# Storing the convolution filters from SBUF to DRAM in fewer, wider DMAs, with the completion counts rescaled

A Trainium2 kernel in raw Bass, reviewed for correctness before it was run.

## The reference

~~~python
import numpy as np
import jax
import jax.numpy as jnp
def _softmax(x, axis=-1):
    return jax.nn.softmax(x, axis=axis)
def _gelu(x):
    return jax.nn.gelu(x, approximate=True)
def _silu(x):
    return jax.nn.silu(x)
def _sigmoid(x):
    return jax.nn.sigmoid(x)
def _layernorm(x, axis=-1, eps=1e-05):
    m = jnp.mean(x, axis=axis, keepdims=True)
    v = jnp.var(x, axis=axis, keepdims=True)
    return (x - m) / jnp.sqrt(v + eps)
def _scatter_add(tgt, idx, src, axis=0):
    return tgt.at[idx].add(src)
def _segment_sum(src, seg, n):
    return jax.ops.segment_sum(src, seg, n)
kernel_name = 'mk_conv_preact_d4_conv_nchw2048_r4_1588b6'
def setup_inputs(seed: int=0):
    np.random.seed(seed)
    _w = jnp.asarray
    def _rec_inputs():
        import jax
        import jax.numpy as jnp
        _gk = jax.random.key(seed)
        x = -0.0003929 + 0.9999 * jax.random.normal(jax.random.fold_in(_gk, 1), (4, 512, 16, 32), jnp.float32)
        return x
    x = _rec_inputs()
    def _L0_conv_setup():
        import jax, jax.numpy as jnp
        import numpy as np
        B, T, H, DH = (4, 512, 16, 32)
        D = H * DH
        F = 1024
        E = 8
        TOP_K = 2
        key = jax.random.key(seed)
        ks = jax.random.split(key, 5)
        s_in = 1.0 / np.sqrt(D)
        s_f = 1.0 / np.sqrt(F)
        return {'stm': jax.random.normal(ks[0], (B, T, H, DH), dtype=jnp.float32), 'gate_w': jax.random.normal(ks[1], (E, D), dtype=jnp.float32) * s_in, 'w1': jax.random.normal(ks[2], (E, F, D), dtype=jnp.float32) * s_in, 'w2': jax.random.normal(ks[3], (E, D, F), dtype=jnp.float32) * s_f, 'w3': jax.random.normal(ks[4], (E, F, D), dtype=jnp.float32) * s_in}
    _L0_conv_all = _L0_conv_setup()
    _L0_conv_in = {k: v for k, v in _L0_conv_all.items() if k in ('gate_w', 'w1', 'w2', 'w3')}
    del _L0_conv_all
    def _L1_conv_setup():
        import jax, jax.numpy as jnp
        import numpy as np
        B, L, H, D = (4, 512, 16, 32)
        KERNEL_SIZES = (3, 7, 15)
        C = H * D
        def _causal_dwconv(x_flat, w):
            k = w.shape[-1]
            return jax.lax.conv_general_dilated(x_flat, w, window_strides=(1,), padding=[(k - 1, 0)], dimension_numbers=('NCH', 'OIH', 'NCH'), feature_group_count=x_flat.shape[1])
        key = jax.random.key(seed)
        k0, k1, k2, k3, k4 = jax.random.split(key, 5)
        x = jax.random.normal(k0, (B, L, H, D), dtype=jnp.float32)
        w3 = jax.random.normal(k1, (C, 1, 3), dtype=jnp.float32) * 0.02
        w7 = jax.random.normal(k2, (C, 1, 7), dtype=jnp.float32) * 0.02
        w15 = jax.random.normal(k3, (C, 1, 15), dtype=jnp.float32) * 0.02
        bound = 1.0 / np.sqrt(3 * D)
        w_mix = jax.random.uniform(k4, (D, 3 * D), dtype=jnp.float32, minval=-bound, maxval=bound)
        return {'x': x, 'w3': w3, 'w7': w7, 'w15': w15, 'w_mix': w_mix}
    _L1_conv_all = _L1_conv_setup()
    _L1_conv_in = {k: v for k, v in _L1_conv_all.items() if k in ('w3', 'w7', 'w15', 'w_mix')}
    del _L1_conv_all
    def _L2_conv_setup():
        import jax, jax.numpy as jnp
        import numpy as np
        B, L, H, D = (4, 512, 16, 32)
        KERNEL_SIZES = (3, 7, 15)
        C = H * D
        def _causal_dwconv(x_flat, w):
            k = w.shape[-1]
            return jax.lax.conv_general_dilated(x_flat, w, window_strides=(1,), padding=[(k - 1, 0)], dimension_numbers=('NCH', 'OIH', 'NCH'), feature_group_count=x_flat.shape[1])
        key = jax.random.key(seed)
        k0, k1, k2, k3, k4 = jax.random.split(key, 5)
        x = jax.random.normal(k0, (B, L, H, D), dtype=jnp.float32)
        w3 = jax.random.normal(k1, (C, 1, 3), dtype=jnp.float32) * 0.02
        w7 = jax.random.normal(k2, (C, 1, 7), dtype=jnp.float32) * 0.02
        w15 = jax.random.normal(k3, (C, 1, 15), dtype=jnp.float32) * 0.02
        bound = 1.0 / np.sqrt(3 * D)
        w_mix = jax.random.uniform(k4, (D, 3 * D), dtype=jnp.float32, minval=-bound, maxval=bound)
        return {'x': x, 'w3': w3, 'w7': w7, 'w15': w15, 'w_mix': w_mix}
    _L2_conv_all = _L2_conv_setup()
    _L2_conv_in = {k: v for k, v in _L2_conv_all.items() if k in ('w3', 'w7', 'w15', 'w_mix')}
    del _L2_conv_all
    def _L3_conv_setup():
        import jax, jax.numpy as jnp
        import numpy as np
        B, L, H, D = (4, 512, 16, 32)
        KERNEL_SIZES = (3, 7, 15)
        C = H * D
        def _causal_dwconv(x_flat, w):
            k = w.shape[-1]
            return jax.lax.conv_general_dilated(x_flat, w, window_strides=(1,), padding=[(k - 1, 0)], dimension_numbers=('NCH', 'OIH', 'NCH'), feature_group_count=x_flat.shape[1])
        key = jax.random.key(seed)
        k0, k1, k2, k3, k4 = jax.random.split(key, 5)
        x = jax.random.normal(k0, (B, L, H, D), dtype=jnp.float32)
        w3 = jax.random.normal(k1, (C, 1, 3), dtype=jnp.float32) * 0.02
        w7 = jax.random.normal(k2, (C, 1, 7), dtype=jnp.float32) * 0.02
        w15 = jax.random.normal(k3, (C, 1, 15), dtype=jnp.float32) * 0.02
        bound = 1.0 / np.sqrt(3 * D)
        w_mix = jax.random.uniform(k4, (D, 3 * D), dtype=jnp.float32, minval=-bound, maxval=bound)
        return {'x': x, 'w3': w3, 'w7': w7, 'w15': w15, 'w_mix': w_mix}
    _L3_conv_all = _L3_conv_setup()
    _L3_conv_in = {k: v for k, v in _L3_conv_all.items() if k in ('w3', 'w7', 'w15', 'w_mix')}
    del _L3_conv_all
    return {'x': x, 'L0_conv_gate_w': _L0_conv_in['gate_w'], 'L0_conv_w1': _L0_conv_in['w1'], 'L0_conv_w2': _L0_conv_in['w2'], 'L0_conv_w3': _L0_conv_in['w3'], 'L1_conv_w3': _L1_conv_in['w3'], 'L1_conv_w7': _L1_conv_in['w7'], 'L1_conv_w15': _L1_conv_in['w15'], 'L1_conv_w_mix': _L1_conv_in['w_mix'], 'L2_conv_w3': _L2_conv_in['w3'], 'L2_conv_w7': _L2_conv_in['w7'], 'L2_conv_w15': _L2_conv_in['w15'], 'L2_conv_w_mix': _L2_conv_in['w_mix'], 'L3_conv_w3': _L3_conv_in['w3'], 'L3_conv_w7': _L3_conv_in['w7'], 'L3_conv_w15': _L3_conv_in['w15'], 'L3_conv_w_mix': _L3_conv_in['w_mix']}
def reference(x, L0_conv_gate_w, L0_conv_w1, L0_conv_w2, L0_conv_w3, L1_conv_w3, L1_conv_w7, L1_conv_w15, L1_conv_w_mix, L2_conv_w3, L2_conv_w7, L2_conv_w15, L2_conv_w_mix, L3_conv_w3, L3_conv_w7, L3_conv_w15, L3_conv_w_mix):
    import jax
    import jax.numpy as jnp
    def _L0_conv_ref(stm, gate_w, w1, w2, w3):
        import jax, jax.numpy as jnp
        import numpy as np
        B, T, H, DH = (4, 512, 16, 32)
        D = H * DH
        F = 1024
        E = 8
        TOP_K = 2
        b, t, h, dh = stm.shape
        d = h * dh
        x = stm.reshape(b * t, d)
        logits = x @ gate_w.T
        top_logit, top_idx = jax.lax.top_k(logits, TOP_K)
        gw = jax.nn.softmax(top_logit.astype(jnp.float32), axis=1).astype(x.dtype)
        out = jnp.zeros_like(x)
        n_expert = w1.shape[0]
        for e in range(n_expert):
            we = jnp.sum(jnp.where(top_idx == e, gw, jnp.zeros_like(gw)), axis=1)
            gate = jax.nn.silu(x @ w1[e].T)
            up = x @ w3[e].T
            y = gate * up @ w2[e].T
            out = out + we[:, None] * y
        return out.reshape(b, t, h, dh)
    def _L1_conv_ref(x, w3, w7, w15, w_mix):
        import jax, jax.numpy as jnp
        import numpy as np
        B, L, H, D = (4, 512, 16, 32)
        KERNEL_SIZES = (3, 7, 15)
        C = H * D
        def _causal_dwconv(x_flat, w):
            k = w.shape[-1]
            return jax.lax.conv_general_dilated(x_flat, w, window_strides=(1,), padding=[(k - 1, 0)], dimension_numbers=('NCH', 'OIH', 'NCH'), feature_group_count=x_flat.shape[1])
        b, l, h, d = x.shape
        n_scales = 3
        x_flat = x.reshape(b, l, h * d).transpose(0, 2, 1)
        outs = [_causal_dwconv(x_flat, w) for w in (w3, w7, w15)]
        y = jnp.concatenate(outs, axis=1)
        y = y.reshape(b, h, n_scales * d, l).transpose(0, 3, 1, 2)
        return jnp.einsum('blhm,dm->blhd', y, w_mix)
    def _L2_conv_ref(x, w3, w7, w15, w_mix):
        import jax, jax.numpy as jnp
        import numpy as np
        B, L, H, D = (4, 512, 16, 32)
        KERNEL_SIZES = (3, 7, 15)
        C = H * D
        def _causal_dwconv(x_flat, w):
            k = w.shape[-1]
            return jax.lax.conv_general_dilated(x_flat, w, window_strides=(1,), padding=[(k - 1, 0)], dimension_numbers=('NCH', 'OIH', 'NCH'), feature_group_count=x_flat.shape[1])
        b, l, h, d = x.shape
        n_scales = 3
        x_flat = x.reshape(b, l, h * d).transpose(0, 2, 1)
        outs = [_causal_dwconv(x_flat, w) for w in (w3, w7, w15)]
        y = jnp.concatenate(outs, axis=1)
        y = y.reshape(b, h, n_scales * d, l).transpose(0, 3, 1, 2)
        return jnp.einsum('blhm,dm->blhd', y, w_mix)
    def _L3_conv_ref(x, w3, w7, w15, w_mix):
        import jax, jax.numpy as jnp
        import numpy as np
        B, L, H, D = (4, 512, 16, 32)
        KERNEL_SIZES = (3, 7, 15)
        C = H * D
        def _causal_dwconv(x_flat, w):
            k = w.shape[-1]
            return jax.lax.conv_general_dilated(x_flat, w, window_strides=(1,), padding=[(k - 1, 0)], dimension_numbers=('NCH', 'OIH', 'NCH'), feature_group_count=x_flat.shape[1])
        b, l, h, d = x.shape
        n_scales = 3
        x_flat = x.reshape(b, l, h * d).transpose(0, 2, 1)
        outs = [_causal_dwconv(x_flat, w) for w in (w3, w7, w15)]
        y = jnp.concatenate(outs, axis=1)
        y = y.reshape(b, h, n_scales * d, l).transpose(0, 3, 1, 2)
        return jnp.einsum('blhm,dm->blhd', y, w_mix)
    def _gn(v, G=32, eps=1e-05):
        B_, C_, H_, W_ = v.shape
        g = v.reshape(B_, G, C_ // G, H_, W_)
        m = jnp.mean(g, axis=(2, 3, 4), keepdims=True)
        s = jnp.var(g, axis=(2, 3, 4), keepdims=True)
        return ((g - m) / jnp.sqrt(s + eps)).reshape(v.shape)
    def _ln_c(v, eps=1e-06):
        m = jnp.mean(v, axis=1, keepdims=True)
        s = jnp.var(v, axis=1, keepdims=True)
        return (v - m) / jnp.sqrt(s + eps)
    def _ln_t(v, eps=1e-05):
        m = jnp.mean(v, axis=-1, keepdims=True)
        s = jnp.var(v, axis=-1, keepdims=True)
        return (v - m) / jnp.sqrt(s + eps)
    def _to_tokens(v):
        B_, C_, H_, W_ = v.shape
        return v.reshape(B_, C_, H_ * W_).transpose(0, 2, 1)
    def _from_tokens(t, like):
        B_, C_, H_, W_ = like.shape
        return t.transpose(0, 2, 1).reshape(B_, C_, H_, W_)
    x = x + _L0_conv_ref(_gn(x), L0_conv_gate_w, L0_conv_w1, L0_conv_w2, L0_conv_w3)
    x = x + _L1_conv_ref(_gn(x), L1_conv_w3, L1_conv_w7, L1_conv_w15, L1_conv_w_mix)
    x = x + _L2_conv_ref(_gn(x), L2_conv_w3, L2_conv_w7, L2_conv_w15, L2_conv_w_mix)
    x = x + _L3_conv_ref(_gn(x), L3_conv_w3, L3_conv_w7, L3_conv_w15, L3_conv_w_mix)
    return x
_drawn_inputs = setup_inputs
def setup_inputs(seed=0):
    import zlib
    import numpy as np
    out = dict(_drawn_inputs(seed))
    spreads = {}
    factors = {'L1_conv_w3': 5.098,
     'L1_conv_w7': 3.57,
     'L2_conv_w3': 5.104,
     'L2_conv_w7': 3.575,
     'L3_conv_w3': 5.106,
     'L3_conv_w7': 3.576}
    for name, (base, spread) in spreads.items():
        noise = np.random.default_rng([zlib.crc32(name.encode()), seed]).standard_normal(out[name].shape)
        drawn = base * np.exp(spread * noise) if base else spread * noise
        out[name] = jnp.asarray(drawn.astype(out[name].dtype))
    for name, factor in factors.items():
        out[name] = (out[name] * factor).astype(out[name].dtype)
    return out
~~~

## The kernel before

This version passed the check below.

Parts that the change does not touch are left out, as marked.

~~~python
import concourse.bass as bass
from concourse import mybir
from contextlib import ExitStack
P = 128
BATCH, SEQ, D, F, E = 4, 512, 512, 1024, 8
QUARTERS = SEQ // P
TILES = BATCH * QUARTERS
TOKENS = BATCH * SEQ
TOP_K = 2
KD = D // P
KF = F // P
GROUP = SEQ // 32
GROUP_LANES = GROUP // QUARTERS
EPS = 1e-5
MAX_BLOCKS = (TOP_K * TOKENS + E * (P - 1)) // P
STRIDE = 2
META = 4
ROW = D + META
LOW = -3.0e38
FREE = 1
LAYERS, HEADS, HD = 3, 16, 32
SCALES = (3, 7, 15)
GROUPS = D // HD
COLS = SEQ
SPAN = GROUP_LANES
SPANS = COLS // SPAN
GROUP_SIZE = GROUP * D
PAIR = 2
LEAD = 4
SCALE_AT = (0, (SCALES[0] + 8) * HD, (SCALES[0] + SCALES[1] + 16) * HD)
LAGS = (sum(SCALES) + 8 * len(SCALES)) * HD
CHUNKS_PER_LAYER = GROUPS * HD // P
CHUNKS = 2 * (E - 1)
FILTERS_FREE = 128
def windows(s):
    return (SCALES[s] + 1) // QUARTERS + 1
def head_units(h):
    return [divmod(3 * h + m, GROUPS) for m in range(3)]
def head_runs(h):
    runs, taken = [], 0
    for s, j in head_units(h):
        if runs and runs[-1][0] == s:
            runs[-1][2] += 1
        else:
            runs.append([s, j, 1, taken])
        taken += windows(s)
    return runs
def head_windows(h):
    return sum(windows(s) for s, _ in head_units(h))
HEAD_ORDER = (11, 12, 13, 14, 15, 10, 6, 7, 8, 9, 0, 1, 2, 3, 4, 5)
LAYER_ORDER = ([(h, pair) for pair in range(2) for h in (11, 12)] + [(h, None) for h in HEAD_ORDER[2:13]]
               + [(h, pair) for pair in range(2) for h in (3, 4, 5)])
LAYER_TASKS = len(LAYER_ORDER)
TAIL = LAYER_TASKS - 6
EARLY = 4
TASKS = [(l, h, pair) for l in range(LAYERS) for h, pair in LAYER_ORDER]
PIECES = [(j, pair) for pair in range(2) for j in range(1, 7)] + [(j, None) for j in (*range(7, GROUPS), 0)]
HALVES = 6
def same_batches(pair, other):
    return pair is None or other is None or pair == other
PIECE_OF = {(j, pair): max(i for i, (group, part) in enumerate(PIECES) if group == j and same_batches(part, pair))
            for j in range(GROUPS) for pair in (0, 1, None)}
def last_use(l, i):
    j, pair = PIECES[i]
    return max(n for n, (layer, h, part) in enumerate(TASKS)
               if layer == l and same_batches(part, pair) and any(group == j for _, group in head_units(h)))
RING = 52
HEAD_SEQUENCE = [(l, h) for l in range(LAYERS) for h in HEAD_ORDER]
RING_AT, RING_AFTER, RING_COUNT = [], [], []
for _i, (_l, _h) in enumerate(HEAD_SEQUENCE):
    _at = RING_AT[-1] + head_windows(HEAD_SEQUENCE[_i - 1][1]) if _i else 0
    if _at + head_windows(_h) > RING:
        _at = 0
    _old = [_n for _n in range(_i)
            if RING_AT[_n] < _at + head_windows(_h) and _at < RING_AT[_n] + head_windows(HEAD_SEQUENCE[_n][1])]
    RING_AT.append(_at)
    RING_AFTER.append(max((_n + 1 for _n, (_layer, _head, _) in enumerate(TASKS)
                           if _old and (_layer, _head) == HEAD_SEQUENCE[_old[-1]]), default=None))
    RING_COUNT.append((_l + 1) * QUARTERS * len(head_runs(_h)))
BANKS = 5
SCALED = 2
SQUARES = 5
SQUARE_AT = {h: n for hs in ((11, 12, 13, 14, 15), (6, 7, 8, 9, 10), (0, 1, 2, 3, 4), (5,)) for n, h in enumerate(hs)}
REDUCTIONS = ((6, range(11, 16), None), (11, range(6, 11), None), (14, range(0, 3), None),
              (16, range(3, 5), 0), (17, range(5, 6), 0), (19, range(3, 5), 1), (20, range(5, 6), 1))
PARTS = len(REDUCTIONS)
PART_END = (5, 7)
SQUARE_AFTER = {h: parts for hs, parts in (((11, 12, 13, 14, 15), 0), ((6, 7, 8, 9, 10), 1), ((0, 1, 2, 3, 4), 2), ((5,), 3))
                for h in hs}
LANE_STATS, LANE_CENTRED, LANE_VARIANCE, LANE_STEPS = 10, 13, 14, 15
STAT_FIRST, STAT_VARIANCE, STAT_STEPS = 4, 4, 5
TURNS = {(2, 1): (9,), (2, 2): (10, 11), (3, 1): (12, 13), (3, 2): (14, 15), (4, 1): (16,), (4, 2): (17, 18),
         (5, 1): (19,), (5, 2): (20, 21)}
STORES = ((7, 11, 16, range(BATCH)), (12, 6, 11, range(BATCH)), (18, 0, 6, range(PAIR)),
          (18, 0, 3, range(PAIR, BATCH)), (21, 3, 6, range(PAIR, BATCH)))
def build(nc, x, gate_wT, w13T, w2T, taps, mixT, out):
    f32, f32r, i32, u32 = mybir.dt.float32, mybir.dt.float32r, mybir.dt.int32, mybir.dt.uint32
    ALU, ACT, AX = mybir.AluOpType, mybir.ActivationFunctionType, mybir.AxisListType
    slots_x = nc.dram_tensor("slots_x", [(MAX_BLOCKS + 1 + E) * P, ROW], f32).ap()
    acc = nc.dram_tensor("acc", [TOKENS + P, D], f32).ap()
    filters = nc.dram_tensor("filters", [HD, CHUNKS * P // HD, 2, LAGS], f32).ap()
    with ExitStack() as ctx:
        def sb(name, shape):
            return ctx.enter_context(nc.sbuf_tensor(name, shape, f32))
        ident = sb("ident", [P, P])
        group_mean = sb("group_mean", [P, P])
        filters_out = ctx.enter_context(nc.semaphore("filters_out"))
        experts_part(nc, x, gate_wT, w13T, w2T, slots_x, acc, ident, group_mean, taps, mixT, filters, filters_out)
        conv_part(nc, acc, out, filters, filters_out, ident, group_mean)
def wait_apart(eng, semaphore, value, counter):
    eng.wait_ge(semaphore, value)
    eng.sem_inc(counter, 1)
def experts_part(nc, x, gate_wT, w13T, w2T, slots_x, acc, ident, group_mean, taps, mixT, filters, filters_out):
    f32, f32r, i32, u32 = mybir.dt.float32, mybir.dt.float32r, mybir.dt.int32, mybir.dt.uint32
    ALU, ACT, AX = mybir.AluOpType, mybir.ActivationFunctionType, mybir.AxisListType
    x_rows = x.rearrange("b (p q) h w -> b p q (h w)", q=QUARTERS)
    with ExitStack() as ctx:
        def sb(name, shape, dt=f32):
            return ctx.enter_context(nc.sbuf_tensor(name, shape, dt))
        def ps(name, shape):
            return ctx.enter_context(nc.psum_tensor(name, shape, f32))
        def sem(name):
            return ctx.enter_context(nc.semaphore(name))
# ... lines 124 to 144 left out
        late_rows = rows[:, :, :].rearrange("p i n -> p (i n)")
        filter_sb = late_rows[:, 0:4 * LAGS].rearrange("p (i s n) -> p i s n", i=2, s=2)
        taps_sb = late_rows[:, 4 * LAGS:4 * LAGS + CHUNKS * sum(SCALES)].rearrange("p (c k) -> p c k", c=CHUNKS)
        mix_at = 4 * LAGS + CHUNKS * sum(SCALES)
        mix_sb = late_rows[:, mix_at:mix_at + CHUNKS * 3 * HD].rearrange("p (c s d) -> p c s d", c=CHUNKS, s=3)
        gate_xT = early_w2.rearrange("p (s k n) -> p s k n", s=2, k=KD)
        place = early_w2.rearrange("p (g i s) -> p g i s", g=2, s=P)
# ... lines 152 to 242 left out
        def load_w13(eng, e, k):
            eng.dma_start(w13_raw[:, k], w13T[bass.ds(e, 1), k].rearrange("o p t n -> (o p) t n"))\
               .then_inc(w13_in[k], 16)
        def load_w2(eng, e, half):
            k = slice(half * KF // 2, (half + 1) * KF // 2)
            eng.dma_start(w2_raw[:, k], w2T[bass.ds(e, 1), :, k].rearrange("o p t n -> (o p) t n"))\
               .then_inc(w2_in[half], 16)
        def last_block_of(eng, e):
            return eng.value_load(table[0:1, bass.ds(e, 1)], min_val=0, max_val=MAX_BLOCKS - 1)
        def all_blocks(eng, new_expert, body, after_first):
            def one_expert(e, first):
                if not isinstance(e, int):
                    new_expert(e, first)
                body(e, first, True)
                after_first(e, first)
                last = last_block_of(eng, e)
                with eng.If(last > first):
                    with eng.Fori(first + 1, last + 1) as g:
                        body(e, g, False)
            one_expert(0, 0)
            with eng.Fori(1, E) as e:
                one_expert(e, last_block_of(eng, e - 1) + 1)
        @block.sync
        def _(sp):
            for b in range(BATCH):
                sp.dma_start(rows[:, b * QUARTERS:(b + 1) * QUARTERS, 0:D], x_rows[b]).then_inc(x_in[b], 16)
            for k in range(KD):
                load_w13(sp, 0, k)
            for half in range(2):
                sp.wait_ge(xT_done, half + 1)
                load_w2(sp, 0, half)
            sp.wait_ge(pads_in, 16 * (E + 1))
            sp.wait_ge(scattered, 16 * TOP_K * TILES)
            sp.wait_ge(xT_done, 3)
            sp.dma_start(taps_sb, taps).then_inc(taps_in, 16)
            sp.dma_start(mix_sb, mixT).then_inc(taps_in, 16)
            with sp.Fori(1, E) as e:
                for k in range(KD):
                    sp.wait_ge(w13_ok, (e - 1) * KD + k + 1)
                    if k >= 2:
                        sp.wait_ge(w13_in[k - 2], 16 * (e + 1))
                    load_w13(sp, e, k)
                for half in range(2):
                    sp.wait_ge(w2_ok, (e - 1) * 2 + half + 1)
                    sp.wait_ge(w13_in[KD - 2 + half], 16 * (e + 1))
                    load_w2(sp, e, half)
                for i in range(2):
                    sp.wait_ge(filter_ok, e * 2 + (i - 1))
                    for a in range(P // HD):
                        sp.dma_start(filters[:, bass.ds(e * 8 + (4 * i + a - 8), 1)].rearrange("r j s n -> r (j s n)"),
                                     filter_sb[a * HD:(a + 1) * HD, i].rearrange("r s n -> r (s n)")).then_inc(filters_out, 16)
        @block.gpsimd
        def _(pool):
            steps = [0]
            def step(ins):
                steps[0] += 1
                ins.then_inc(pool_step, 1)
                pool.wait_ge(pool_step, steps[0])
            step(nc.gpsimd.memset(ident[:, :], 0.0))
            step(nc.gpsimd.affine_select(out=ident[:, :], in_=ident[:, :], compare_op=ALU.not_equal, fill=1.0,
                                         base=0, pattern=[[-1, P]], channel_multiplier=1))
            step(nc.gpsimd.memset(group_mean[:, :], 1.0 / GROUP_LANES))
            blocks = group_mean[:, :].rearrange("p (a c) -> p a c", c=GROUP_LANES)
            step(nc.gpsimd.affine_select(out=blocks, in_=blocks, compare_op=ALU.is_ge, fill=0.0, base=0,
                                         pattern=[[-GROUP_LANES, P // GROUP_LANES], [0, GROUP_LANES]],
                                         channel_multiplier=1))
            step(nc.gpsimd.affine_select(out=blocks, in_=blocks, compare_op=ALU.is_ge, fill=0.0,
                                         base=GROUP_LANES - 1,
                                         pattern=[[GROUP_LANES, P // GROUP_LANES], [0, GROUP_LANES]],
                                         channel_multiplier=-1))
            nc.gpsimd.memset(ones, 1.0).then_inc(consts, 1)
            step(nc.gpsimd.memset(from_here, 1.0))
            step(nc.gpsimd.affine_select(out=from_here, in_=from_here, compare_op=ALU.is_ge, fill=0.0,
                                         base=0, pattern=[[-1, P]], channel_multiplier=1))
            step(nc.gpsimd.memset(pad_row, 0.0))
            step(nc.gpsimd.memset(pad_row[:, D + 1:D + 2], -1.0))
            step(nc.gpsimd.iota(pad_id[:, :], pattern=[[0, 1]], base=TOKENS, channel_multiplier=1))
            step(nc.gpsimd.tensor_copy(pad_row[:, D:D + 1].bitcast(i32), pad_id[:, :]))
            step(nc.gpsimd.iota(ids[:, :].rearrange("p (b q) -> p b q", q=QUARTERS),
                                pattern=[[SEQ, BATCH], [1, QUARTERS]], base=0, channel_multiplier=QUARTERS))
            step(nc.gpsimd.iota(rev[:, :], pattern=[[-1, E]], base=E, channel_multiplier=0,
                                allow_small_or_imprecise_dtypes=True))
            step(nc.gpsimd.iota(thresholds[:, :], pattern=[[P, TILES]], base=0, channel_multiplier=0,
                                allow_small_or_imprecise_dtypes=True))
            step(nc.gpsimd.memset(thresholds[:, 0:1], -1.0))
            step(nc.gpsimd.iota(slot_row, pattern=[[1, P]], base=0, channel_multiplier=0,
                                allow_small_or_imprecise_dtypes=True))
            step(nc.gpsimd.iota(my_slot[:, :], pattern=[[0, 1]], base=0, channel_multiplier=1,
                                allow_small_or_imprecise_dtypes=True))
            step(nc.gpsimd.iota(spare[:, :], pattern=[[P, E]], base=(MAX_BLOCKS + 1) * P, channel_multiplier=1,
                                allow_small_or_imprecise_dtypes=True))
            step(nc.gpsimd.memset(restart[:, :, :], 1.0))
            nc.gpsimd.memset(restart[:, :, 0:1], 0.0).then_inc(consts, 1)
            pool.wait_ge(w13_in[KD - 1], 16)
            pool.dma_start(acc[0:TOKENS, :].rearrange("(p a) n -> p (a n)", p=P),
                           x.rearrange("b (p a) h w -> (b p) (a h w)", a=TOKENS // P)).then_inc(acc_ready, 16)
            pool.dma_start(acc[TOKENS:TOKENS + P, :], pad_row[:, 0:D]).then_inc(acc_ready, 16)
            pool.wait_ge(running_ready, 1)
            behind_group = running[:, 0, STRIDE - 1:TILES:STRIDE]
# ... lines 342 to 351 left out
            for j in range(TOP_K):
                for i in range(TILES):
                    pool.indirect_dma_start(
                        out=slots_x[:, :], out_offset=bass.IndirectOffsetOnAxis(slot_id[:, j, i:i + 1].bitcast(u32), 0),
                        in_=rows[:, i, :], in_offset=None).then_inc(scattered, 16)
            def pad(e):
                pool.indirect_dma_start(
                    out=slots_x[:, :], out_offset=bass.IndirectOffsetOnAxis(pad_slot_id[:, e:e + 1].bitcast(u32), 0),
                    in_=pad_row, in_offset=None).then_inc(pads_in, 16)
            pool.wait_ge(pad_slots_ready, 1)
# ... lines 362 to 370 left out
            pool.dma_start(block_row[:, :], slots_x[3 * P:4 * P, 0:D]).then_inc(row_in, 16)
            nc.gpsimd.memset(filter_sb, 0.0).then_inc(filter_zero, 1)
            pool.wait_ge(acc_ready, 32)
            def add_block(g):
                wait_apart(pool, y_ok, g + 1 + FREE, passed)
                pool.indirect_dma_start(
                    out=acc[:, :], out_offset=bass.IndirectOffsetOnAxis(meta[:, 0:1].bitcast(u32), 0),
                    in_=y_row[:, 0:D], in_offset=None, compute_op=ALU.add).then_inc(added, 16)
                wait_apart(pool, added, 16 * (g + 1), passed)
            def weigh_block(g):
                pool.dma_start(meta[:, :], slots_x[bass.ds(g * P, P), D:ROW]).then_inc(meta_in, 16)
                wait_apart(pool, meta_in, 16 * (g + 1), passed)
                nc.gpsimd.tensor_scalar(weight[:, :], meta[:, 1:2], my_slot[:, :], meta[:, 3:4],
# ... lines 384 to 389 left out
            def body(e, g, first):
                if isinstance(g, int):
                    return
                with pool.If(g > 2):
                    pool.wait_ge(xT_done, g + 1)
                    pool.dma_start(block_row[:, :], slots_x[bass.ds((g + 1) * P, P), 0:D]).then_inc(row_in, 16)
                with pool.If(g > 1):
                    add_block(g - 2)
# ... lines 398 to 405 left out
        def _(act):
# ... lines 407 to 443 left out
            def after_first(e, g0):
                split_w2(e, g0)
                if not isinstance(e, int):
                    for i in range(2):
                        act.wait_ge(product_ok, e * 2 + (i - 1))
                        nc.scalar.activation(filter_sb[:, i, 0].bitcast(f32r), filter_sb[:, i, 1], ACT.Copy).then_inc(filter_hi_ok, 1)
            def xT_high(g):
                act.wait_ge(xT_done, g + 1)
# ... lines 452 to 479 left out
        def _(dve):
# ... lines 481 to 504 left out
            def normalise(b):
# ... lines 506 to 508 left out
                nc.vector.tensor_scalar(r, r, gmv[:, b, 0:1], rstd[:, b, 2:3], ALU.subtract, ALU.mult).then_inc(normed, 1)
            dve.sem_inc(filters_out, FILTERS_FREE)
            for b in range(BATCH):
                lane_statistics(b)
# ... lines 513 to 550 left out
            step(nc.vector.tensor_tensor(running[:, :, :], running[:, :, :], nblocks[:, 3, :, None].to_broadcast([P, E, TILES]), ALU.add))
            dve.sem_inc(running_ready, 1)
            step(nc.vector.tensor_tensor(slot[:, :, :], running[:, :, :].rearrange("p e i -> p i e"),
                                         hT_ps[:, 0, :].rearrange("p (i e) -> p i e", e=E), ALU.subtract))
            step(nc.vector.tensor_tensor(both_slots, slot[:, None, :, :].to_broadcast([P, TOP_K, TILES, E]), both_picks, ALU.mult))
            step(nc.vector.tensor_reduce(best[:, 6:8, :], both_slots, axis=AX.X, op=ALU.add))
            count(nc.vector.tensor_copy(slot_id[:, :, :], best[:, 6:8, :]))
            count(nc.vector.tensor_copy(rows[:, :, D + 1], best[:, 6, :]))
            flush()
            dve.sem_inc(rows_ready, 1)
            def find_places(g, slots):
                nc.vector.tensor_tensor(place[:, g], slot_row[:, None, :].to_broadcast([P, TILES, P]),
                                        slots[:, :, None].to_broadcast([P, TILES, P]), ALU.is_equal).then_inc(place_ok, 1)
            step(nc.vector.tensor_tensor(best[:, 4, :], best[:, 6, :], best[:, 7, :], ALU.min))
            find_places(0, best[:, 4, :])
            def block_1_and_pads():
                step(nc.vector.tensor_scalar(best[:, 0:2, :], best[:, 6:8, :], float(P), -LOW, ALU.is_lt, ALU.mult))
                step(nc.vector.tensor_tensor(best[:, 0:2, :], best[:, 0:2, :], best[:, 6:8, :], ALU.add))
                step(nc.vector.tensor_tensor(best[:, 2, :], best[:, 0, :], best[:, 1, :], ALU.min))
                step(nc.vector.tensor_scalar(best[:, 2, :], best[:, 2, :], float(P), None, ALU.subtract))
                find_places(1, best[:, 2, :])
                behind, beyond, shift = (pad_slot[:, n, 0:E] for n in range(3))
                step(nc.vector.tensor_scalar(behind, running[:, :, TILES - 1], my_slot[:, :], None, ALU.add))
                step(nc.vector.scalar_tensor_tensor(beyond, nblocks[:, 1, :], float(P), behind, ALU.mult, ALU.is_le))
                step(nc.vector.tensor_tensor(shift, spare[:, :], behind, ALU.subtract))
                step(nc.vector.tensor_tensor(shift, shift, beyond, ALU.mult))
                step(nc.vector.tensor_tensor(behind, behind, shift, ALU.add))
                step(nc.vector.tensor_scalar(pad_slot[:, 0, E:E + 1], nblocks[:, 1, E - 1:E], float(P), my_slot[:, :], ALU.mult, ALU.add))
                nc.vector.tensor_copy(pad_slot_id[:, :], pad_slot[:, 0, :]).then_inc(pad_slots_ready, 1)
            def split_w13(e, g0, chunks=range(KD)):
                for k in chunks:
                    dve.wait_ge(w13_hi_ok, KD * e + (k + 1))
                    nc.vector.tensor_tensor(w13_lo[:, k], w13_raw[:, k], w13_hi[:, k].bitcast(f32),
                                            ALU.subtract).then_inc(w13_ok, 1)
            def split_w2(e, g0):
                for half in range(2):
                    dve.wait_ge(w2_hi_ok, 2 * e + (half + 1))
                    k = slice(half * KF // 2, (half + 1) * KF // 2)
                    nc.vector.tensor_tensor(w2_lo[:, k], w2_raw[:, k], w2_hi[:, k].bitcast(f32),
                                            ALU.subtract).then_inc(w2_ok, 1)
            def after_first(e, g0):
                split_w2(e, g0)
                if isinstance(e, int):
                    dve.wait_ge(taps_in, 32)
                    dve.wait_ge(filter_zero, 1)
                    return
                for i in range(2):
                    c = bass.ds(e * 2 + (i - 2), 1)
                    dve.wait_ge(filters_out, e * 128 + (64 * i - 64))
                    tap = 0
                    for s, k in enumerate(SCALES):
                        at = SCALE_AT[s] + (QUARTERS - 1) * HD
                        last = nc.vector.tensor_tensor(
                            filter_sb[:, i, 1, at:at + k * HD].rearrange("p (k d) -> p k d", d=HD),
                            taps_sb[:, c, tap:tap + k].rearrange("p o k -> p (o k)")[:, :, None].to_broadcast([P, k, HD]),
                            mix_sb[:, c, s, :].to_broadcast([P, k, HD]), ALU.mult)
                        tap += k
                    last.then_inc(product_ok, 1)
                for i in range(2):
                    dve.wait_ge(filter_hi_ok, e * 2 + (i - 1))
                    nc.vector.tensor_tensor(filter_sb[:, i, 1].bitcast(f32r), filter_sb[:, i, 1], filter_sb[:, i, 0],
                                            ALU.subtract).then_inc(filter_ok, 1)
            def xT_low(g):
                dve.wait_ge(xT_hi_ok, g + 1)
                nc.vector.tensor_tensor(xT_lo[:, :, :].rearrange("p a n -> p (a n)"), xT_ps[:, :],
                                        xT_hi[:, :, :].rearrange("p a n -> p (a n)").bitcast(f32), ALU.subtract).then_inc(xT_ok, 1)
            def hT_low(g):
                dve.wait_ge(hT_hi_ok, g + 1)
                nc.vector.tensor_tensor(hT_lo[:, :, :], hT_ps[:, :, :], hT_hi[:, :, :].bitcast(f32),
                                        ALU.subtract).then_inc(hT_ok, 1)
            def body(e, g, first):
                if not isinstance(g, int):
                    hT_low(g - 1)
                dve.wait_ge(silu_ok, g + 1)
                if not isinstance(g, int):
                    dve.wait_ge(hT_done, g)
                nc.vector.tensor_tensor(hidden[:, :].rearrange("p (a n) -> p a n", a=2),
                                        silu[:, :].rearrange("p (a n) -> p a n", a=2), up_ps[:, :, :],
                                        ALU.mult).then_inc(hidden_ok, 1)
                xT_low(g + 1)
            split_w13(0, 0, range(KD // 2))
            block_1_and_pads()
            xT_low(0)
            split_w13(0, 0, range(KD // 2, KD))
            all_blocks(dve, split_w13, body, after_first)
            hT_low(last_block_of(dve, E - 1))
        @block.tensor
        def _(pe):
            pe.sem_inc(down_done, FREE)
            pe.wait_ge(pool_step, 5)
            def group_means(b):
                pe.wait_ge(averaged, b + 1)
                nc.tensor.matmul(up_ps[:, 0, 2 * b:2 * b + 2], group_mean[:, :], mv[:, b, :], start=True, stop=True).then_inc(stat_ps, 1)
            def group_deviation(b):
                pe.wait_ge(centred, b + 1)
                nc.tensor.matmul(up_ps[:, 1, b:b + 1], group_mean[:, :], dev[:, b, 1:2], start=True, stop=True).then_inc(stat_ps, 1)
            def transpose_batch(b):
# ... lines 648 to 760 left out
def conv_part(nc, acc, out, filters, filters_out, ident, group_mean):
    f32, f32r = mybir.dt.float32, mybir.dt.float32r
    ALU, ACT, AX = mybir.AluOpType, mybir.ActivationFunctionType, mybir.AxisListType
    acc_rows = acc[0:TOKENS, :].rearrange("(b p q) n -> b p q n", p=P, q=QUARTERS)
    out_rows = out.rearrange("b (p q) h w -> b p q (h w)", q=QUARTERS)
    filter_rows = filters.rearrange("r j s n -> r (j s) n")
    with ExitStack() as ctx:
        def sb(name, shape, dt=f32):
            return ctx.enter_context(nc.sbuf_tensor(name, shape, dt))
        def ps(name, shape):
            return ctx.enter_context(nc.psum_tensor(name, shape, f32))
        def sem(name):
            return ctx.enter_context(nc.semaphore(name))
# ... lines 774 to 809 left out
        normed = sem("normed_c")
        high_ok = sem("high_ok")
        low_ok = sem("low_ok")
        head_done = sem("head_done")
        summed = sem("summed")
        squared = sem("squared")
        reduced = sem("reduced")
        totalled = sem("totalled")
        stat_step = sem("stat_step")
        rooted = sem("rooted_c")
        offset_ok = sem("offset_ok")
        restored = sem("restored")
        unturned = sem("unturned")
        placed = sem("placed")
        stored = sem("stored")
        block = ctx.enter_context(nc.Block(name="convolutions"))
        def columns(pair):
            return slice(0, COLS) if pair is None else slice(pair * COLS // 2, (pair + 1) * COLS // 2)
        def spans(pair):
            return slice(0, SPANS) if pair is None else slice(pair * SPANS // 2, (pair + 1) * SPANS // 2)
        def batches(pair):
            return range(BATCH) if pair is None else range(PAIR * pair, PAIR * (pair + 1))
        def over_spans(t, pair):
            n = SPANS if pair is None else SPANS // 2
            return t[:, spans(pair), None].to_broadcast([P, n, SPAN])
        def by_span(t):
            return t.rearrange("p (g f) -> p g f", f=SPAN)
        def split_of(j, part, pair):
            bs = batches(pair)
            return split[:, j, part, bs.start:bs.stop, LEAD:LEAD + P]
        def by_batch(t):
            return t.rearrange("p (b n) -> p b n", n=P)
        @block.sync
        def _(sp):
            def load_rows(b):
                sp.dma_start(rowed[:, b], acc_rows[b]).then_inc(rows_in[b], 16)
            def load_filters(i):
                l, h = HEAD_SEQUENCE[i]
                if RING_AFTER[i] is not None:
                    sp.wait_ge(head_done, RING_AFTER[i])
                for s, j0, n, taken in head_runs(h):
                    at, width = (RING_AT[i] + taken) * 2 * P, windows(s) * P
                    for q in range(QUARTERS):
                        begin = SCALE_AT[s] + (QUARTERS - 1 - q) * HD
                        sp.dma_start(ring[HD * q:HD * (q + 1), at:at + 2 * n * width].bitcast(f32).rearrange("r (a n) -> r a n", n=width),
                                     filter_rows[:, 2 * (l * GROUPS + j0):2 * (l * GROUPS + j0 + n), begin:begin + width]).then_inc(ring_in[h], 16)
            load_rows(0)
            load_rows(1)
            sp.wait_ge(filters_out, FILTERS_FREE + 64 * CHUNKS)
            load_filters(0)
            load_rows(2)
            load_rows(3)
            for i in range(1, len(HEAD_SEQUENCE)):
                load_filters(i)
            stores = 0
            for tasks, first, end, bs in STORES:
                sp.wait_ge(placed, tasks)
                for b in bs:
                    sp.dma_start(out_rows[b, :, :, first * HD:end * HD], rowed[:, b, :, first * HD:end * HD]).then_inc(stored, 16)
                    stores += 1
            sp.wait_ge(stored, 16 * stores)
        @block.gpsimd
        def _(pool):
            nc.gpsimd.memset(whole[:, :], 1.0 / GROUP_SIZE).then_inc(zeroed, 1)
            nc.gpsimd.memset(split[:, :, :, :, 0:LEAD].bitcast(f32), 0.0).then_inc(zeroed, 1)
            last = LAYERS - 1
            pool.wait_ge(offset_ok, 2)
            for i, (j, pair) in enumerate(PIECES):
                pool.wait_ge(centred, (last - 1) * len(PIECES) + i + 1)
                nc.gpsimd.tensor_tensor(by_span(stream[:, j, columns(pair)]), by_span(stream[:, j, columns(pair)]),
                                        over_spans(offset, pair), ALU.add).then_inc(restored, 1)
        @block.scalar
        def _(act):
            def lane_roots(pair):
                act.wait_ge(lane_step, LANE_STEPS * pair + LANE_VARIANCE)
                nc.scalar.activation(lane_std[:, :], lane_var[:, :], ACT.Sqrt).then_inc(lane_root, 1)
            def take_stream(i):
                j, pair = PIECES[i]
                act.wait_ge(turned, i + 1)
                nc.scalar.activation(stream[:, j, columns(pair)], turn_ps[i % 2][:, columns(pair)], ACT.Copy).then_inc(streamed, 1)
            def high(l, i):
                j, pair = PIECES[i]
                n = l * len(PIECES) + i
                if l:
                    act.wait_ge(head_done, last_use(l - 1, i) + 1)
                act.wait_ge(normed, n + 1)
                nc.scalar.activation(split_of(j, 0, pair), by_batch(scaled[n % SCALED][:, columns(pair)]), ACT.Copy).then_inc(high_ok, 1)
            def square(n):
                l, h, pair = TASKS[n]
                act.wait_ge(summed, n + 1)
                if l or SQUARE_AFTER[h]:
                    act.wait_ge(reduced, 2 * (PARTS * l + SQUARE_AFTER[h]))
                nc.scalar.activation(squares[:, SQUARE_AT[h], columns(pair)], stream[:, h, columns(pair)], ACT.Square).then_inc(squared, 1)
            def root(l, pair):
                act.wait_ge(stat_step, STAT_FIRST + STAT_STEPS * (2 * (l - 1) + pair) + STAT_VARIANCE)
                nc.scalar.activation(std[:, spans(pair)], var[:, spans(pair)], ACT.Sqrt).then_inc(rooted, 1)
            def place(n):
# ... lines 907 to 909 left out
                bs = batches(pair)
                nc.scalar.activation(rowed[:, bs.start:bs.stop, :, h * HD:(h + 1) * HD].rearrange("p b q d -> p (b q) d"),
                                     turn_ps[k % 2][:, columns(pair)].rearrange("p (m d) -> p m d", d=HD), ACT.Copy).then_inc(placed, 1)
            lane_roots(0)
            take_stream(0)
# ... lines 915 to 943 left out
        def _(dve):
            def lane_steps(pair):
# ... lines 946 to 960 left out
                for b in range(PAIR):
                    at = (PAIR * pair + b) * P
                    nc.vector.tensor_scalar(stream[:, :, at:at + P].rearrange("p j (q d) -> p j q d", d=HD),
                                            rowed[:, PAIR * pair + b].rearrange("p q (j d) -> p j q d", d=HD),
                                            group[:, b, 0:1], None, ALU.subtract).then_inc(first_ok, 1)
                dve.wait_ge(lane_stat, 2 * pair + 2)
# ... lines 967 to 1061 left out
            for l in range(1, LAYERS):
                base = (l - 1) * LAYER_TASKS
                part = PARTS * (l - 1)
                for k in range(EARLY, TAIL):
                    add(base + k)
                    for r, (end, heads, pair) in enumerate(REDUCTIONS):
                        if end == k:
                            reduce(part + r, base + k, heads, pair)
                add(base + TAIL)
                add(base + TAIL + 1)
                reduce(part + 3, base + TAIL + 1, range(3, 5), 0)
                add(base + TAIL + 2)
                reduce(part + 4, base + TAIL + 2, range(5, 6), 0)
                add(base + TAIL + 3)
                stats_begin(l, 0)
# ... lines 1077 to 1082 left out
                low(l, 1)
                reduce(part + 5, base + TAIL + 4, range(3, 5), 1)
                low(l, 2)
                add(base + TAIL + 5)
                reduce(part + 6, base + TAIL + 5, range(5, 6), 1)
                norm(l, 3)
                norm(l, 4)
# ... lines 1090 to 1107 left out
        def _(pe):
# ... lines 1109 to 1130 left out
            def unturn(n):
# ... lines 1132 to 1138 left out
                last.then_inc(unturned, 1)
            def total(l, part):
                end, heads, pair = REDUCTIONS[part]
                r = PARTS * (l - 1) + part
                pe.wait_ge(reduced, 2 * (r + 1))
                if part == PART_END[0]:
                    pe.wait_ge(stat_step, STAT_FIRST + STAT_STEPS * 2 * (l - 1) + STAT_VARIANCE - 1)
                if part == 0:
                    pe.wait_ge(stat_step, STAT_FIRST + STAT_STEPS * 2 * (l - 1))
                nc.tensor.matmul(stat_ps[:, 0, :, spans(pair)], whole[:, :], partial[r % 2][:, :, spans(pair)],
                                 start=(part == 0), stop=(part == PARTS - 1), skip_group_check=True).then_inc(totalled, 1)
            def head(n):
                l, h, pair = TASKS[n]
# ... lines 1152 to 1159 left out
                for u, (s, j) in enumerate(units):
# ... lines 1161 to 1163 left out
                    for a in range(windows(s)):
                        kernel_hi, kernel_lo = (ring[:, (2 * at + part * windows(s) + a) * P:(2 * at + part * windows(s) + a + 1) * P]
                                                for part in range(2))
                        x_hi, x_lo = (split[:, j, part, bs.start:bs.stop, LEAD - a:LEAD - a + P] for part in range(2))
                        if a == 0:
                            pe.wait_ge(high_ok, piece)
# ... lines 1170 to 1176 left out
            def between(n, u):
# ... lines 1178 to 1187 left out
                if l < LAYERS - 1 and u == 1:
                    for part, task in ((0, 9), (1, 14), (2, 17), (3, 18)):
                        if k == task:
                            total(l + 1, part)
                if l < LAYERS - 1 and u == 2 and k == 18:
                    total(l + 1, 4)
# ... lines 1194 to 1213 left out
_OUT = (BATCH, SEQ, 16, 32)
def kernel(**inputs):
# ... lines 1216 to 1222 left out
    gate_wT = a["L0_conv_gate_w"].T.reshape(KD, P, E).transpose(1, 0, 2)
    taps = np.zeros((P, CHUNKS, sum(SCALES)), np.float32)
    mixT = np.zeros((P, CHUNKS, len(SCALES), HD), np.float32)
    for l in range(LAYERS):
        mix = a[f"L{l + 1}_conv_w_mix"]
        for j in range(GROUPS):
            c, lanes = l * CHUNKS_PER_LAYER + j // 4, slice(j % 4 * HD, (j % 4 + 1) * HD)
            for s, k in enumerate(SCALES):
                m = (GROUPS * s + j) % 3
                begin = sum(SCALES[:s])
                taps[lanes, c, begin:begin + k] = a[f"L{l + 1}_conv_w{k}"][j * HD:(j + 1) * HD, 0, ::-1]
                mixT[lanes, c, s, :] = mix[:, m * HD:(m + 1) * HD].T
    arrays = {"x": a["x"], "gate_wT": gate_wT, "w13T": w13T, "w2T": w2T, "taps": taps, "mixT": mixT}
    arrays = {f"in_{k}": np.ascontiguousarray(v) for k, v in arrays.items()}
    nc = bacc.Bacc("TRN2", target_bir_lowering=False, num_devices=1)
    args = [nc.dram_tensor(k, v.shape, mybir.dt.from_np(v.dtype), kind="ExternalInput").ap() for k, v in arrays.items()]
    out = nc.dram_tensor("out", _OUT, mybir.dt.float32, kind="ExternalOutput").ap()
# ... lines 1240 to 1242 left out
~~~

## The change

During experts 1 to 7 the kernel builds two 128-lane chunks of convolution filter per expert and stores their high and low parts in the DRAM tensor `filters`. The change replaces four 32-partition stores per chunk with two 128-partition stores, one for the high part and one for the low. The DRAM side is permuted to `a r n`, so that partition `a * 32 + r` lands in row `r` of group `a`. Counts on `filters_out` drop from 64 to 32 per chunk, and each store now first waits until at most two earlier ones are outstanding.

~~~diff
--- before.py
+++ after.py
@@ -30,9 +30,9 @@
 SCALE_AT = (0, (SCALES[0] + 8) * HD, (SCALES[0] + SCALES[1] + 16) * HD)
 LAGS = (sum(SCALES) + 8 * len(SCALES)) * HD
 CHUNKS_PER_LAYER = GROUPS * HD // P
 CHUNKS = 2 * (E - 1)
-FILTERS_FREE = 128
+FILTERS_FREE = 64
 def windows(s):
     return (SCALES[s] + 1) // QUARTERS + 1
 def head_units(h):
     return [divmod(3 * h + m, GROUPS) for m in range(3)]
@@ -287,11 +287,12 @@
                     sp.wait_ge(w13_in[KD - 2 + half], 16 * (e + 1))
                     load_w2(sp, e, half)
                 for i in range(2):
                     sp.wait_ge(filter_ok, e * 2 + (i - 1))
-                    for a in range(P // HD):
-                        sp.dma_start(filters[:, bass.ds(e * 8 + (4 * i + a - 8), 1)].rearrange("r j s n -> r (j s n)"),
-                                     filter_sb[a * HD:(a + 1) * HD, i].rearrange("r s n -> r (s n)")).then_inc(filters_out, 16)
+                    for part in range(2):
+                        sp.wait_ge(filters_out, e * 64 + (32 * i + 16 * part - 32))
+                        sp.dma_start(filters[:, bass.ds(e * 8 + (4 * i - 8), P // HD), part].rearrange("r a n -> a r n"),
+                                     filter_sb[:, i, part]).then_inc(filters_out, 16)
         @block.gpsimd
         def _(pool):
             steps = [0]
             def step(ins):
@@ -595,9 +596,9 @@
                     dve.wait_ge(filter_zero, 1)
                     return
                 for i in range(2):
                     c = bass.ds(e * 2 + (i - 2), 1)
-                    dve.wait_ge(filters_out, e * 128 + (64 * i - 64))
+                    dve.wait_ge(filters_out, e * 64 + (32 * i - 32))
                     tap = 0
                     for s, k in enumerate(SCALES):
                         at = SCALE_AT[s] + (QUARTERS - 1) * HD
                         last = nc.vector.tensor_tensor(
@@ -854,9 +855,9 @@
                         sp.dma_start(ring[HD * q:HD * (q + 1), at:at + 2 * n * width].bitcast(f32).rearrange("r (a n) -> r a n", n=width),
                                      filter_rows[:, 2 * (l * GROUPS + j0):2 * (l * GROUPS + j0 + n), begin:begin + width]).then_inc(ring_in[h], 16)
             load_rows(0)
             load_rows(1)
-            sp.wait_ge(filters_out, FILTERS_FREE + 64 * CHUNKS)
+            sp.wait_ge(filters_out, FILTERS_FREE + 32 * CHUNKS)
             load_filters(0)
             load_rows(2)
             load_rows(3)
             for i in range(1, len(HEAD_SEQUENCE)):
~~~

## The check

The check is the build for the chip, then a run in the instruction-level simulator with its race detector on. The run must end, and the outputs must be finite and agree with the reference within bounds. The ways it can end:

A. it passes
B. a data race: two accesses to the same memory (SBUF, PSUM or DRAM) that nothing orders, a PSUM bank conflict among them
C. a semaphore race: a wait that different increments can meet, or an increment or clear that is not ordered with a wait and can change what the wait sees
D. deadlock or hang: instructions wait on each other for ever, whether the build finds the cycle, the simulator stops, or the run times out
E. NaN or inf turns up in an output or on the way
F. wrong values: finite, but they differ from the reference by more than the check allows
G. a read of memory that was never written or still holds another tile's data, or an access out of bounds
H. the build refuses the kernel: no space, an operand or instruction that the hardware rules do not allow, or a check of the builder such as low-precision accumulation
I. the chip stops the program with an error

## The review, before the run

**Operand shapes of the new store (least trusted).** `filters` is [32, 56, 2, 1568]. Indexing with `bass.ds(..., P // HD), part` gives [32, 4, 1568], and `"r a n -> a r n"` makes it [4, 32, 1568]. The source `filter_sb[:, i, part]` is [128, 1568].

Element counts agree (200,704 each) and so does the walking order: source partition `a * 32 + r` pairs with destination (a, r). Every other `dma_start` shown gives both sides one shape, so a builder that demands equal shapes would refuse this one.

The Trainium skill's DMA page chooses the engine count from each side's slowest dimension separately, which fits two differently split patterns. Here 4 and 128 allow four engines: slow, but legal.

If the builder instead split the source into 4 × 32, a later SBUF dimension would step partitions. The same page says such a pattern mis-addresses. As written, the source keeps all 128 partitions in dim 0 and the blocking is on the DRAM side.

**Indices.** The group start is `e * 8 + 4 * i - 8`. It is 0 at e=1, i=0, and 52 at e=7, i=1, so the last slice ends at 56, the size of the dimension. Old group `e*8 + 4*i + a - 8` equals the new start plus a. `part` selects high or low on both sides, as the reader's `(j s)` order expects.

**Counts on `filters_out`.** It starts at `FILTERS_FREE` = 64. Each trip adds 2 × 2 × 16 = 64, over seven trips 448, final 512. The convolution wait is 64 + 32 × 14 = 512, which needs every store.

**DVE reuse of `filter_sb`.** The wait is `e * 64 + (32 * i - 32)`.
- At e=1 it asks 32 and 64, both met by the initial credit.
- At e=2, i=0 it asks 96: the credit plus both parts of chunk (1, 0).
- At e=2, i=1 it asks 128: everything from trip 1.

Stores of trip e are issued only after `filter_ok`, which DVE raises after both of these waits. The i=1 wait is therefore always for the full total. The i=0 wait is partial, just as in the passing version, and by then later SP weight loads have already arrived.

**New SP wait.** Number the stores n = 4(e−1) + 2i + part. The wait is for 16n + 32, while 64 + 16n have been promised, so it asks for all but two stores. Stores 0 to 2 pass on the credit; store 3 asks 80, one completion.

Up to three stores can be in flight on the one semaphore, so partial increments from different stores could meet this wait. It protects no bytes, because buffer reuse is guarded by DVE's own wait. The earlier version already had a partial wait over several stores of this queue. A strict semaphore detector remains a small risk.

**Deadlock.** SP waits only for stores it has already issued, and those depend on no later instruction. With part=0 the wait is already implied by `filter_ok`. None found.

**Data ready before the store.** ACT writes the high part and raises `filter_hi_ok`. DVE waits on that, writes the low part and raises `filter_ok`, on which SP waits. Both parts are ordered before either store. Zero columns come from Pool's memset, and DVE waits on `filter_zero` before its first product.

**ACT overwriting the high part.** It waits on `product_ok`, which follows DVE's wait for both old stores of that chunk. Safe.

**DRAM overlap.** The two parts write disjoint 1568-element runs. The old stores were interleaved over rows in the same way. Readers wait for 512.

**Dtype and numerics.** Both sides are f32, so no cast is needed on the SP queue. The values and the arithmetic are unchanged.

**Chances:** A 56%, B 4%, C 8%, D 2%, E 1%, F 5%, G 3%, H 20%, I 1%.

Forecast: A.

## The result

The version failed with a semaphore race.

~~~text
SemaphoreRace: SP (I-6580) waits for semaphore $100 filters_out >= 80, which can be met by SP (I-153) (incremented it to 80) and also by SP (I-170) (incremented it to 112): on hardware the wait may pass after either.
~~~

## The repair

A later version passed the same check. Against the failing version:

~~~diff
--- before.py
+++ after.py
@@ -283,19 +283,19 @@
                         sp.wait_ge(w13_in[k - 2], 16 * (e + 1))
                     load_w13(sp, e, k)
                 for half in range(2):
                     sp.wait_ge(w2_ok, (e - 1) * 2 + half + 1)
                     sp.wait_ge(w13_in[KD - 2 + half], 16 * (e + 1))
                     load_w2(sp, e, half)
                 for i in range(2):
                     sp.wait_ge(filter_ok, e * 2 + (i - 1))
                     for part in range(2):
-                        sp.wait_ge(filters_out, e * 64 + (32 * i + 16 * part - 32))
+                        sp.wait_ge(filters_out, e * 64 + (32 * i + 16 * part))
                         sp.dma_start(filters[:, bass.ds(e * 8 + (4 * i - 8), P // HD), part].rearrange("r a n -> a r n"),
                                      filter_sb[:, i, part]).then_inc(filters_out, 16)
         @block.gpsimd
         def _(pool):
             steps = [0]
             def step(ins):
                 steps[0] += 1
                 ins.then_inc(pool_step, 1)
                 pool.wait_ge(pool_step, steps[0])
~~~

## Why

**The lines.** The change adds a wait in front of each store: `sp.wait_ge(filters_out, e * 64 + (32 * i + 16 * part - 32))`. Each store then adds 16 to the same semaphore with `.then_inc(filters_out, 16)`. The semaphore starts at 64, from `dve.sem_inc(filters_out, FILTERS_FREE)`.

**Arithmetic for trip e=1.** Number its four stores 0 to 3.
- Stores 0, 1 and 2 wait for 32, 48 and 64. The credit alone meets all three, so nothing orders these stores by completion and all can be in flight together.
- Store 3 waits for 80, which needs 16 counts beyond the credit.

Any one of the three stores may supply those counts. In the run, whichever finished first took the count from 64 to 80. This is the message: the wait is for `>= 80`, and the recorded increments reach 80 and 112, the first and third steps of 16 above 64. Store 3 sits behind the wait, so all three steps come from stores 0 to 2. The message holds that on hardware the wait may pass after either, so the wait does not say which store is done.

In later trips, of the four SP waits only the one at i=1, part=1 is loose. DVE waits for the full total before its second chunk's products, and SP learns of that through `filter_ok`. That covers the waits at i=0 and at i=1, part=0. The fourth wait of a trip asks for 64e + 16 while three stores of that trip may be outstanding.

**A second loose wait.** DVE's `dve.wait_ge(filters_out, e * 64 + (32 * i - 32))` at e=2, i=0 asks for 96 and is meant to stand for stores 0 and 1. In the failing version stores 2 and 3 can supply those 32 counts instead. By that count alone, DVE could then overwrite `filter_sb[:, 0, 1]` while stores 0 and 1 still read that chunk. The run stopped at the SP wait and reported nothing here.

**The repair.** One line changes: `- 32` goes. Store n now waits for 64 + 16n, the credit plus every earlier store. Store 0 passes on the credit (64); stores 1, 2 and 3 ask 80, 96 and 112. At most one store is in flight, so each count is reached through exactly one store, and the 80 can come only from store 0.

It also sharpens DVE's wait without touching it: 96 is now reached only when store 1 finishes, and store 1 started only after store 0 finished. So it cures the ordering and does more than quiet the detector. The price is that the stores run one at a time.

The credit of 64, the DVE formula, the final wait for 512 and the `"r a n -> a r n"` pattern stay as they were. None of them causes this failure, and the passing run shows the build and the values accept them.

**Not settled.** The earlier version had no SP wait on `filters_out` before its stores, and its DVE wait at e=2, i=0 covered four of the eight stores that could be in flight. It passed, and nothing shown says why the detector accepted that. Whether it would have flagged DVE's wait in the failing version is not run. Removing the new SP wait, with the rest of the change kept, is not run. The message names two increments and leaves out the one to 96; why is not shown.

## On a chip

The SP wait passing early does no direct harm, since the stores write disjoint parts of `filters` and the convolutions wait for all 512 counts. By reading the code, the wait that guards bytes is DVE's wait for 96, and its count alone does not show that stores 0 and 1 have finished reading `filter_sb`. The Trainium skill's DMA page supports this: DMAs in flight on one semaphore can fill each other's counts, and by its rule for slowest dimensions 4 and 128 each store uses four engines, so 12 of its 16 counts arrive at issue. The next expert's weight loads may still cover the reads: they are issued later on the same queue, DVE's `w13_hi_ok` and `w2_hi_ok` waits appear to follow their arrival, and the same page says that when a later descriptor on one engine's queue completes, earlier ones there have finished reading. That would need the loads to use every engine the stores use, and the ACT lines that wait for the loads are not printed. No chip run is shown.

## The review in hindsight

The review found the exact wait: "store 3 asks 80, one completion", with "Up to three stores can be in flight on the one semaphore". It named the cause, gave C 8% and chose A.

Two steps led it away. "It protects no bytes" answers the question for a data race; the check lists a wait that different increments can meet as a fault of its own, whatever the wait protects. The appeal to the earlier version's partial wait took acceptance of a DVE wait as acceptance of a new SP wait.

The stated reason, that reuse is "guarded by DVE's own wait", was also too strong. The review read 96 as "the credit plus both parts of chunk (1, 0)", but 96 can equally be the credit plus stores 2 and 3. The added remark that later weight loads have arrived is no proof as given, since completion on one queue need not follow issue order; it would need the loads to cover every engine the stores use. Comparing each wait with the sum of increments already issued (80 against 112, 96 against 128) shows both before any run.

The index, count and shape checks held: the repair kept all those lines and passed. The 20% on H went to a pattern that builds.

## What to carry to other kernels

When several DMAs in flight increment one semaphore, compare each wait with the credit plus everything issued by then. If the wait asks for less than that total, neither the credit nor an earlier wait ordered before it already covers it, and the DMAs it leaves out were not held back until the counted ones had finished, different completions can satisfy it, and the detector may report a semaphore race even where the wait guards no bytes. Either wait for the full total before issuing the next DMA, as the repair does, or follow the skill's DMA page and give each in-flight slot its own semaphore.
